# A change to a kernel

A Trainium2 kernel in Tile for eight cores. Each change is traced through the code before it is run; then its result is given, and at the end why.

## The inputs

From the reference program:

~~~python
kernel_name = 'mk_flamingo_gated_d1_seqx_r4_6cda47'
~~~

The reference program's inputs, by name, type and shape, before any split over the cores:

~~~text
x: bfloat16 [16, 256, 512]
ctx_2048: bfloat16 [16, 256, 512]
g_xattn: bfloat16 [1]
g_ffn: bfloat16 [1]
L0_xattn_time_decay: bfloat16 [512]
L0_xattn_time_first: bfloat16 [512]
L0_ffn_gate_w: bfloat16 [8, 512]
L0_ffn_wd: bfloat16 [8, 128, 512]
L0_ffn_bd: bfloat16 [8, 128]
L0_ffn_wu: bfloat16 [8, 512, 128]
L0_ffn_bu: bfloat16 [8, 512]
L0_ffn_ws_d: bfloat16 [128, 512]
L0_ffn_bs_d: bfloat16 [128]
L0_ffn_ws_u: bfloat16 [512, 128]
L0_ffn_bs_u: bfloat16 [512]
~~~

## The kernel

This version passes the check below.

~~~python
from concourse import mybir
from concourse.replica_groups import get_cc_xor_peer_info
BF = mybir.dt.bfloat16
F32 = mybir.dt.float32
ET = mybir.EngineType
ALU = mybir.AluOpType
ACT = mybir.ActivationFunctionType
AX = mybir.AxisListType
SHARD = ("core_a", "core_b", "hbm")
GROUPS = [list(range(8))]
LIFT = 30.0
def input_shard_spec():
    return {
        "x": (SHARD, None, None),
        "ctx_2048": (SHARD, None, None),
        "L0_ffn_wd": (SHARD, None, None),
        "L0_ffn_wu": (SHARD, None, None),
    }
def kernel(tc, ins, outs):
    nc = tc.nc
    V, S, P, T = nc.vector, nc.scalar, nc.gpsimd, nc.tensor
    out = outs[0]
    with (
        tc.sbuf_pool(name="const", bufs=1) as cp,
        tc.sbuf_pool(name="work", bufs=2) as wp,
        tc.psum_pool(name="ps", bufs=1) as pp,
    ):
        x_tok = cp.tile([128, 2, 2, 512], BF, name="x_tok")
        v_tok = cp.tile([128, 2, 2, 512], BF, name="v_tok")
        xr = ins["x"].rearrange("b (j p) c -> p b j c", p=128)
        vr = ins["ctx_2048"].rearrange("b (j p) c -> p b j c", p=128)
        sm = cp.tile([17, 128], BF, name="sm")
        gate8 = cp.tile([8, 512], BF, name="gate8")
        wd_n = cp.tile([128, 2, 512], BF, name="wd_n")
        wu_n = cp.tile([128, 2, 4, 128], BF, name="wu_n")
        brow = cp.tile([9, 512], BF, name="brow")
        gbc = cp.tile([128, 2], BF, name="gbc")
        r4 = lambda a: a.rearrange("(a p) -> a p", p=128)
        nc.sync.dma_start(out=x_tok[:, 0], in_=xr[:, 0])
        nc.scalar.dma_start(out=sm[0:4, :], in_=r4(ins["L0_xattn_time_first"]))
        nc.sync.dma_start(out=v_tok[:, 0], in_=vr[:, 0])
        nc.scalar.dma_start(out=sm[4:8, :], in_=r4(ins["L0_xattn_time_decay"]))
        nc.sync.dma_start(out=x_tok[:, 1], in_=xr[:, 1])
        nc.scalar.dma_start(out=gbc[:, 0:1], in_=ins["g_xattn"][:].partition_broadcast(128))
        nc.scalar.dma_start(out=gbc[:, 1:2], in_=ins["g_ffn"][:].partition_broadcast(128))
        nc.sync.dma_start(out=wd_n[:, 0], in_=ins["L0_ffn_wd"][0])
        nc.sync.dma_start(out=v_tok[:, 1], in_=vr[:, 1])
        nc.sync.dma_start(out=wu_n[:, 0], in_=ins["L0_ffn_wu"][0].rearrange("(a p) b -> p a b", p=128))
        nc.sync.dma_start(out=sm[8:16, :], in_=ins["L0_ffn_bd"][:])
        nc.sync.dma_start(out=sm[16:17, :], in_=r4(ins["L0_ffn_bs_d"]))
        nc.sync.dma_start(out=wd_n[:, 1], in_=ins["L0_ffn_ws_d"][:])
        nc.sync.dma_start(out=wu_n[:, 1], in_=ins["L0_ffn_ws_u"].rearrange("(a p) b -> p a b", p=128))
        nc.sync.dma_start(out=gate8[:], in_=ins["L0_ffn_gate_w"][:])
        nc.sync.dma_start(out=brow[0:8, :], in_=ins["L0_ffn_bu"][:])
        nc.sync.dma_start(out=brow[8:9, :], in_=ins["L0_ffn_bs_u"].rearrange("(a p) -> a p", a=1))
        epsc = cp.tile([128, 1], F32, name="epsc")
        identf = cp.tile([128, 128], F32, name="identf")
        identb = cp.tile([128, 128], BF, name="identb")
        onesb = cp.tile([128, 128], BF, name="onesb")
        onec = cp.tile([128, 1], F32, name="onec")
        tg = cp.tile([128, 2], F32, name="tg")
        c12 = cp.tile([128, 2, 4], F32, name="c12")
        wdec = cp.tile([128, 4], F32, name="wdec")
        st = cp.tile([128, 4, 6], F32, name="st")
        mv = cp.tile([128, 4, 2], F32, name="mv")
        rs1 = cp.tile([128, 4], F32, name="rs1")
        nm1 = cp.tile([128, 4], F32, name="nm1")
        o_t = cp.tile([128, 4, 512], BF, name="o_t")
        gath = cp.tile([128, 4, 8, 512], BF, name="gath")
        k_tok = cp.tile([128, 2, 2, 512], BF, name="k_tok")
        wsum = cp.tile([128, 2], F32, name="wsum")
        wjunk = cp.tile([128, 512], BF, name="wjunk")
        sjunk = cp.tile([128, 512], BF, name="sjunk")
        negm = cp.tile([128, 4], F32, name="negm")
        mhalf = cp.tile([128, 2], F32, name="mhalf")
        gT_b = cp.tile([128, 4, 8], BF, name="gT_b")
        wd_c = cp.tile([128, 2, 512], BF, name="wd_c")
        wmine = cp.tile([128, 2, 512], BF, name="wmine")
        wsh = cp.tile([128, 2, 512], BF, name="wsh")
        wall = cp.tile([128, 8, 1024], BF, name="wall")
        gateT = cp.tile([128, 4, 9], F32, name="gateT")
        gmean = cp.tile([128, 8], F32, name="gmean")
        bdT = cp.tile([128, 9], F32, name="bdT")
        eu = cp.tile([128, 4], F32, name="eu")
        tgh = cp.tile([128, 1], F32, name="tgh")
        tt, qq = [], []
        for b in range(2):
            sh = dict(EE=([128, 2, 4, 256], BF), vT=([128, 4, 256], BF), EV=([128, 2, 4, 256], BF),
                      Aa=([128, 4, 257], F32), Bb=([128, 4, 257], F32), M=([128, 4], F32), b12=([128, 2, 4], F32))
            tt.append({n: cp.tile(shape, dt, name=n + str(b)) for n, (shape, dt) in sh.items()})
        for q in range(4):
            sh = dict(num=([128, 4, 128], F32), den=([128, 4, 128], F32), x1T=([128, 4, 128], F32),
                      x1b=([128, 4, 128], BF), hT=([128, 4, 128], BF), lgT=([9, 128], F32), st2=([128, 6], F32),
                      mv2=([128, 2], F32), vv=([128, 1], F32), r2=([128, 1], F32), rbc=([128, 128], BF),
                      lg=([128, 8], F32), top=([128, 8], F32), dd=([128, 8], F32), mk=([128, 8], F32),
                      hs=([128, 1], F32), comb=([128, 9], BF), combT=([9, 128], BF))
            qq.append({n: cp.tile(shape, dt, name=n + "q" + str(q)) for n, (shape, dt) in sh.items()})
        def ln1_stats(b, j):
            V.bn_stats(st[:, 2 * b + j, :], x_tok[:, b, j, :])
        def ln1_aggr(b):
            sl = slice(2 * b, 2 * b + 2)
            for j in range(2):
                V.bn_aggr(mv[:, 2 * b + j, :], st[:, 2 * b + j, :])
            S.activation(rs1[:, sl], mv[:, sl, 1], ACT.Ln, bias=epsc[:])
            S.activation(rs1[:, sl], rs1[:, sl], ACT.Exp, scale=-0.5)
            P.tensor_scalar(negm[:, sl], mv[:, sl, 0], -1.0, 0.0, ALU.mult, ALU.add)
        def ln1_k(b, j):
            i = 2 * b + j
            if b == 0:
                V.tensor_scalar(k_tok[:, b, j, :], x_tok[:, b, j, :], mv[:, i, 0:1], rs1[:, i:i + 1],
                                ALU.subtract, ALU.mult)
            else:
                P.tensor_tensor(nm1[:, i:i + 1], negm[:, i:i + 1], rs1[:, i:i + 1], ALU.mult)
                P.tensor_scalar(k_tok[:, b, j, :], x_tok[:, b, j, :], rs1[:, i:i + 1], nm1[:, i:i + 1],
                                ALU.mult, ALU.add)
        def tr(src, b, h, name):
            ps = pp.tile([128, 2, 256], F32, name=name, tag="tr", bufs=3)
            for c2 in range(2):
                ct = 2 * h + c2
                for j in range(2):
                    T.matmul(ps[:, c2, j * 128:(j + 1) * 128], src[:, b, j, ct * 128:(ct + 1) * 128], identb[:],
                             start=True, stop=True)
            return ps
        def st_kt(b, h):
            tt[b]["kT", h] = tr(k_tok, b, h, "kT")
        def st_max(b, h):
            t, cs = tt[b], slice(2 * h, 2 * h + 2)
            V.tensor_reduce(t["M"][:, cs], t["kT", h][:], AX.X, ALU.max)
            V.tensor_tensor(t["b12"][:, :, cs], c12[:, :, cs],
                            t["M"][:, cs].unsqueeze(1).to_broadcast([128, 2, 2]), ALU.subtract)
        def st_exp(b, h, a, c2):
            t, ct = tt[b], 2 * h + c2
            S.activation(t["EE"][:, a, ct, :], t["kT", h][:, c2, :], ACT.Exp, bias=t["b12"][:, a, ct:ct + 1])
        def st_eu(b, ct):
            P.tensor_scalar(tt[b]["EE"][:, 1, ct, :], tt[b]["EE"][:, 0, ct, :], eu[:, ct:ct + 1], 0.0,
                            ALU.mult, ALU.add)
        def st_pv(b, h):
            tt[b]["pv", h] = tr(v_tok, b, h, "pv")
        def st_vT(b, h):
            S.copy(tt[b]["vT"][:, 2 * h:2 * h + 2, :], tt[b]["pv", h][:])
        wb = lambda ct: wdec[:, ct:ct + 1].to_broadcast([128, 256])
        def js(q):
            return slice((q % 2) * 128, (q % 2) * 128 + 128)
        def scan(buf, src, q):
            t, j = tt[q // 2], q % 2
            for ct in range(4):
                init = 0.0 if j == 0 else t[buf][:, ct, 128:129]
                V.tensor_tensor_scan(t[buf][:, ct, 1 + 128 * j:129 + 128 * j],
                                     wdec[:, ct:ct + 1].to_broadcast([128, 128]), src[:, ct, js(q)], init,
                                     ALU.mult, ALU.add)
        def st_scanB(q):
            t = tt[q // 2]
            scan("Bb", t["EE"][:, 0], q)
        def st_denadd(q):
            t = tt[q // 2]
            if q % 2 == 0:
                P.tensor_copy(t["Bb"][:, :, 0:1], t["EE"][:, 0, :, 0:1])
            P.tensor_tensor(qq[q]["den"][:], t["Bb"][:, :, js(q)], t["EE"][:, 1, :, js(q)], ALU.add)
        def st_EV(q, a, eng):
            t = tt[q // 2]
            eng.tensor_tensor(t["EV"][:, a, :, js(q)], t["EE"][:, a, :, js(q)], t["vT"][:, :, js(q)], ALU.mult)
        def st_scanA(q):
            scan("Aa", tt[q // 2]["EV"][:, 0], q)
        def st_numadd(q):
            t = tt[q // 2]
            if q % 2 == 0:
                P.tensor_copy(t["Aa"][:, :, 0:1], t["EV"][:, 0, :, 0:1])
            P.tensor_tensor(qq[q]["num"][:], t["Aa"][:, :, js(q)], t["EV"][:, 1, :, js(q)], ALU.add)
        def st_den(q):
            den = qq[q]["den"][:]
            S.activation(den, den, ACT.Ln)
            S.activation(den, den, ACT.Exp, scale=-1.0)
        def st_px(q):
            ps = pp.tile([128, 4, 128], F32, name="px", tag="tr", bufs=3)
            for ct in range(4):
                T.matmul(ps[:, ct, :], x_tok[:, q // 2, q % 2, ct * 128:(ct + 1) * 128], identb[:],
                         start=True, stop=True)
            qq[q]["px"] = ps
        def st_x1(q):
            t = qq[q]
            V.scalar_tensor_tensor(t["num"][:], t["num"][:], tg[:, 0:1], t["den"][:], ALU.mult, ALU.mult)
            V.tensor_tensor(t["x1T"][:], t["num"][:], t["px"][:], ALU.add)
        def st_x1b(q):
            P.tensor_copy(qq[q]["x1b"][:], qq[q]["x1T"][:])
        def st_wc(s):
            S.activation(wjunk[:], wd_n[:, s], ACT.Identity, scale=-1.0 / 512, accum_out=wsum[:, s:s + 1])
            P.tensor_scalar(wd_c[:, s], wd_n[:, s], 1.0, wsum[:, s:s + 1], ALU.mult, ALU.add)
        def st_wt(s):
            pw = pp.tile([128, 2, 512], BF, name="pw", tag="acc", bufs=2)
            for ct in range(4):
                T.transpose(pw[:, 1, ct * 128:(ct + 1) * 128], wu_n[:, s, ct], identb[:])
            for ct in range(4):
                T.transpose(pw[:, 0, ct * 128:(ct + 1) * 128], wd_c[:, s, ct * 128:(ct + 1) * 128], identb[:])
            return pw
        def st_gate():
            ps_g = pp.tile([128, 4, 8], F32, name="ps_g", tag="down", bufs=2)
            for ct in range(4):
                T.matmul(ps_g[:, ct, :], gate8[:, ct * 128:(ct + 1) * 128], identb[:8, :8], start=True, stop=True)
            S.copy(gT_b[:], ps_g[:])
            ps_m = pp.tile([128, 8], F32, name="ps_m", tag="small", bufs=1)
            for ct in range(4):
                T.matmul(ps_m[:], onesb[:], gT_b[:, ct, :], start=(ct == 0), stop=(ct == 3))
            S.activation(gmean[:], ps_m[:], ACT.Copy, scale=1.0 / 512)
            P.tensor_tensor(gateT[:, :, 1:9], gT_b[:], gmean[:].unsqueeze(1).to_broadcast([128, 4, 8]), ALU.subtract)
            ps_b = pp.tile([128, 9], F32, name="ps_b", tag="small", bufs=1)
            T.matmul(ps_b[:], sm[:], identb[:17, 8:17], start=True, stop=True)
            S.copy(bdT[:], ps_b[:])
        def r_logits(q):
            t = qq[q]
            t["ps_l"] = pp.tile([9, 128], F32, name="ps_l", tag="small", bufs=1)
            for ct in range(4):
                T.matmul(t["ps_l"][:], gateT[:, ct, :], t["x1T"][:, ct, :], start=(ct == 0), stop=(ct == 3))
            S.copy(t["lgT"][:], t["ps_l"][:])
        def r_tok(q):
            t = qq[q]
            t["ps_x"] = pp.tile([128, 512], BF, name="ps_x", tag="tr", bufs=3)
            for ct in range(4):
                T.transpose(t["ps_x"][:, ct * 128:(ct + 1) * 128], t["x1b"][:, ct, :], identb[:])
        def r_bn(q):
            t = qq[q]
            V.bn_stats(t["st2"][:], t["ps_x"][:])
            V.bn_aggr(t["mv2"][:], t["st2"][:])
        def r_pow(q):
            t = qq[q]
            P.tensor_scalar(t["vv"][:], t["mv2"][:, 1:2], 1e-5, 1.0, ALU.add, ALU.mult)
            P.tensor_tensor(t["r2"][:], t["vv"][:], mhalf[:, 0:1], ALU.pow)
        def r_top(q):
            t = qq[q]
            ps_t = pp.tile([128, 9], F32, name="ps_t", tag="small", bufs=1)
            T.matmul(ps_t[:], t["lgT"][:], identf[:9, :9], start=True, stop=True)
            V.tensor_copy(t["lg"][:], ps_t[:, 1:9])
            V.max(t["top"][:], t["lg"][:])
            V.tensor_scalar(t["hs"][:], t["top"][:, 0:1], t["top"][:, 1:2], -0.5, ALU.add, ALU.mult)
            V.tensor_scalar(t["mk"][:], t["lg"][:], t["top"][:, 1:2], tgh[:], ALU.is_ge, ALU.mult)
            V.tensor_scalar(t["dd"][:], t["lg"][:], t["hs"][:], None, ALU.add)
        def r_rbc(q):
            t = qq[q]
            ps_r = pp.tile([128, 128], F32, name="ps_r", tag="tr", bufs=3)
            T.matmul(ps_r[:], t["r2"][:].to_broadcast([128, 128]), identf[:], start=True, stop=True)
            S.copy(t["rbc"][:], ps_r[:])
        def r_h(q):
            t = qq[q]
            V.tensor_tensor(t["hT"][:], t["x1b"][:], t["rbc"][:].unsqueeze(1).to_broadcast([128, 4, 128]), ALU.mult)
        def r_comb(q):
            t = qq[q]
            S.activation(t["dd"][:], t["dd"][:], ACT.Tanh, scale=t["r2"][:])
            V.scalar_tensor_tensor(t["comb"][:, 0:8], t["dd"][:], 1.0, t["mk"][:], ALU.add, ALU.mult)
        def r_combT(q):
            t = qq[q]
            ps_c = pp.tile([9, 128], F32, name="ps_c", tag="small", bufs=1)
            T.matmul(ps_c[:], t["comb"][:], identb[:], start=True, stop=True)
            S.copy(t["combT"][:], ps_c[:])
        def w_down(e, ct):
            t = wall[:, e, :] if e < 8 else wsh[:].rearrange("p a f -> p (a f)")
            return t[:, ct * 128:(ct + 1) * 128]
        def w_up(e):
            return wall[:, e, 512:1024] if e < 8 else wsh[:, 1, :]
        GRP = [[0, 1, 2, 3], [4, 5, 6], [7, 8]]
        def f_res(q):
            t = qq[q]
            t["acc"] = pp.tile([128, 512], F32, name="acc", tag="acc", bufs=2)
            for ct in range(4):
                T.matmul(t["acc"][:, ct * 128:(ct + 1) * 128], t["x1b"][:, ct, :], identb[:],
                         start=(ct == 0), stop=False, skip_group_check=True)
        def f_bias(q):
            t = qq[q]
            T.matmul(t["acc"][:], t["combT"][:], brow[:], start=False, stop=False, skip_group_check=True)
        def f_down(q, g):
            t, es = qq[q], GRP[g]
            pd = pp.tile([128, 4, 128], F32, name="pd", tag="down", bufs=2)
            for i, e in enumerate(es):
                for ct in range(4):
                    T.matmul(pd[:, i, :], w_down(e, ct), t["hT"][:, ct, :], start=(ct == 0), stop=(ct == 3))
            t["g", g] = wp.tile([128, 4, 128], BF, name="g", bufs=3)
            for i, e in enumerate(es):
                S.activation(t["g", g][:, i, :], pd[:, i, :], ACT.Gelu, bias=bdT[:, e:e + 1])
        def f_pc(q, g):
            t = qq[q]
            t["pc", g] = pp.tile([128, 4, 128], F32, name="pc", tag="tr", bufs=3)
            for i, e in enumerate(GRP[g]):
                T.matmul(t["pc", g][:, i, :], t["comb"][:, e:e + 1].to_broadcast([128, 128]), identb[:],
                         start=True, stop=True)
        def f_gw(q, g):
            t, n = qq[q], len(GRP[g])
            t["gw", g] = wp.tile([128, 4, 128], BF, name="gw", bufs=3)
            V.tensor_tensor(t["gw", g][:, :n], t["g", g][:, :n], t["pc", g][:, :n], ALU.mult)
        def f_up(q, g):
            t = qq[q]
            for i, e in enumerate(GRP[g]):
                T.matmul(t["acc"][:], t["gw", g][:, i, :], w_up(e), start=False,
                         stop=(e == 8), skip_group_check=True)
        def f_out(q):
            S.copy(o_t[:, q, :], qq[q]["acc"][:])
        outr = out.rearrange("(r b) (j p) c -> p b j r c", r=8, p=128)
        def gather(q, cc):
            ov = outr[:, q // 2, q % 2]
            for arm in tc.SwitchCoreId([ET.Pool, ET.SP], n=128):
                rank = arm.logical % 8
                if rank != 0:
                    info = get_cc_xor_peer_info(arm.logical, rank)
                    cc.remote_dma(gath[:, q, rank, :], o_t[:, q, :], remote_sem=cc.sems[q], pid=info.peer_pid,
                                  routing_id=info.peer_routing_id, dma_engine_mask=info.peer_dma_mask)
                else:
                    nc.sync.dma_start(out=ov[:, 0, :], in_=o_t[:, q, :])
                    cc.wait_entry_barrier(synchronizes=[gath[:, q, 1:8, :]])
                    tot = sum(bin(get_cc_xor_peer_info(arm.logical ^ r, r).peer_dma_mask).count("1")
                              for r in range(1, 8))
                    cc.wait_inc(cc.sems[q], tot, acquire=[gath[:, q, 1:8, :]])
                    nc.sync.dma_start(out=ov[:, 1:8, :], in_=gath[:, q, 1:8, :])
        def warm(n):
            pwm = pp.tile([128, 512], F32, name="pwm", tag="acc", bufs=2)
            for _ in range(n):
                T.matmul(pwm[:], onesb[:], wm_b[:], start=True, stop=True)
        wm_b = cp.tile([128, 512], BF, name="wm_b")
        with tc.manual_schedule(engines={ET.DVE, ET.Activation, ET.PE, ET.Pool}):
            S.preload_act_table_set("natural_log_exp_and_others")
            V.memset(epsc[:], 1e-5)
            P.memset(identf[:], 1.0)
            P.affine_select(out=identf[:], in_=identf[:], compare_op=ALU.is_equal, fill=0.0, base=0,
                            pattern=[[-1, 128]], channel_multiplier=1)
            V.memset(onesb[:], 1.0)
            V.memset(wm_b[:], 0.0)
            V.memset(onec[:], 1.0)
            V.memset(mhalf[:], -0.5)
            V.memset(gateT[:, :, 0:1], 1.0)
            V.tensor_copy(identb[:], identf[:])
            ln1_stats(0, 0)
            ln1_stats(0, 1)
            ln1_aggr(0)
            ln1_stats(1, 0)
            ps_s = pp.tile([128, 8], F32, name="ps_s", tag="small", bufs=1)
            T.matmul(ps_s[:], sm[0:8, :], identb[:8, :8], start=True, stop=True)
            ln1_k(0, 0)
            V.tensor_scalar(c12[:, 0, :], ps_s[:, 0:4], 70.0, 0.0, ALU.min, ALU.max)
            ln1_k(0, 1)
            V.tensor_scalar(c12[:, 0, :], c12[:, 0, :], -1.0, LIFT, ALU.mult, ALU.add)
            V.tensor_scalar(eu[:], ps_s[:, 0:4], 70.0, None, ALU.min)
            V.tensor_tensor(c12[:, 1, :], eu[:], c12[:, 0, :], ALU.add)
            ln1_stats(1, 1)
            st_wc(0)
            S.activation(wdec[:], ps_s[:, 4:8], ACT.Exp)
            S.activation(wdec[:], wdec[:], ACT.Exp, scale=-1.0)
            S.activation(eu[:], eu[:], ACT.Exp)
            st_kt(0, 0)
            st_kt(0, 1)
            st_pv(0, 0)
            st_max(0, 0)
            st_max(0, 1)
            ln1_aggr(1)
            ln1_k(1, 0)
            ln1_k(1, 1)
            for h in range(2):
                for c2 in range(2):
                    st_exp(0, h, 0, c2)
            st_vT(0, 0)
            st_exp(0, 0, 1, 0)
            st_exp(0, 0, 1, 1)
            pw0 = st_wt(0)
            st_pv(0, 1)
            st_vT(0, 1)
            st_exp(0, 1, 1, 0)
            st_exp(0, 1, 1, 1)
            P.tensor_scalar(tg[:], gbc[:], 20.0, 1.0, ALU.min, ALU.mult)
            S.activation(tg[:], tg[:], ACT.Exp, scale=2.0)
            S.activation(tg[:], tg[:], ACT.Ln, bias=onec[:])
            S.activation(tg[:], tg[:], ACT.Exp, scale=-1.0)
            P.tensor_scalar(tg[:], tg[:], -2.0, 1.0, ALU.mult, ALU.add)
            P.tensor_scalar(tgh[:], tg[:, 1:2], 0.5, 0.0, ALU.mult, ALU.add)
            for t in qq:
                P.tensor_copy(t["comb"][:, 8:9], tg[:, 1:2])
            st_scanB(0)
            st_scanB(1)
            st_EV(0, 0, V)
            st_scanA(0)
            st_EV(0, 1, V)
            S.copy(wmine[:], pw0[:])
            st_denadd(0)
            st_numadd(0)
            with tc.collective(replica_groups=GROUPS, shared_outs=[wall[:]], sems=1) as cc:
                inc = cc.remote_dma_broadcast_einops(
                    wall[:], wmine[:].rearrange("p a f -> p (a f)"), remote_sem=cc.sems[0], repeat="R p f -> S p R f")
                cc.wait_inc(cc.sems[0], inc, acquire=[wall[:]])
            st_denadd(1)
            st_kt(1, 0)
            st_px(0)
            st_max(1, 0)
            st_kt(1, 1)
            st_max(1, 1)
            st_gate()
            st_den(0)
            st_exp(1, 0, 0, 0)
            st_exp(1, 0, 0, 1)
            st_x1(0)
            st_x1b(0)
            st_EV(1, 0, V)
            st_scanA(1)
            st_EV(1, 1, V)
            st_numadd(1)
            st_exp(1, 1, 0, 0)
            st_exp(1, 1, 0, 1)
            st_pv(1, 0)
            st_pv(1, 1)
            for ct in range(4):
                st_eu(1, ct)
            r_logits(0)
            r_tok(0)
            st_den(1)
            st_px(1)
            st_scanB(2)
            r_bn(0)
            r_pow(0)
            st_vT(1, 0)
            st_vT(1, 1)
            r_top(0)
            st_x1(1)
            st_x1b(1)
            st_denadd(2)
            st_scanB(3)
            st_denadd(3)
            f_res(0)
            st_wc(1)
            pw1 = st_wt(1)
            r_rbc(0)
            r_h(0)
            st_EV(2, 0, V)
            st_EV(2, 1, P)
            st_den(2)
            st_den(3)
            with tc.collective(replica_groups=GROUPS, shared_outs=[gath[:]], sems=4) as cc:
                S.preload_act_table_set("gelu_and_others")
                r_comb(0)
                f_down(0, 0)
                st_scanA(2)
                st_numadd(2)
                f_pc(0, 0)
                f_down(0, 1)
                r_logits(1)
                r_tok(1)
                r_bn(1)
                r_pow(1)
                f_gw(0, 0)
                r_top(1)
                f_up(0, 0)
                f_pc(0, 1)
                r_combT(0)
                S.copy(wsh[:], pw1[:])
                f_gw(0, 1)
                f_down(0, 2)
                f_pc(0, 2)
                r_rbc(1)
                r_h(1)
                f_bias(0)
                f_up(0, 1)
                f_gw(0, 2)
                r_comb(1)
                st_px(2)
                st_x1(2)
                st_x1b(2)
                f_res(1)
                f_down(1, 0)
                f_up(0, 2)
                f_out(0)
                st_EV(3, 0, V)
                st_EV(3, 1, P)
                st_scanA(3)
                st_numadd(3)
                def ffn(q, nxt, mid=None):
                    f_pc(q, 0)
                    f_down(q, 1)
                    if nxt:
                        r_logits(q + 1)
                        r_tok(q + 1)
                        r_bn(q + 1)
                        r_pow(q + 1)
                    f_gw(q, 0)
                    if nxt:
                        r_top(q + 1)
                    f_up(q, 0)
                    f_pc(q, 1)
                    r_combT(q)
                    f_gw(q, 1)
                    f_down(q, 2)
                    f_pc(q, 2)
                    if nxt:
                        r_rbc(q + 1)
                        r_h(q + 1)
                    f_bias(q)
                    f_up(q, 1)
                    f_gw(q, 2)
                    if nxt:
                        r_comb(q + 1)
                    if mid:
                        mid()
                    if nxt:
                        f_res(q + 1)
                        f_down(q + 1, 0)
                    f_up(q, 2)
                    f_out(q)
                def x1_last():
                    st_px(3)
                    st_x1(3)
                    st_x1b(3)
                ffn(1, True, x1_last)
                ffn(2, True)
                gather(0, cc)
                gather(1, cc)
                ffn(3, False)
                gather(2, cc)
                gather(3, cc)
~~~

## The check

Each version is built for the chip and then run in the instruction-level simulator with its race detector on. The run must end, and the outputs must be finite and agree with the reference within bounds. A version can fail by a data race, a semaphore race, a deadlock, NaN or inf, wrong values, a read of memory that it has not written, or a refusal by the build. The simulator fills memory that was never written with NaN and refuses most reads of bytes that still belong to an earlier tile. Tile gives a tile its slot at its first write; tiles of one tag take their slots in the order in which the code first writes them, while other ready work may be reordered; a deadlock over slots is found when the kernel is built.

## Change 1, to the kernel above

~~~diff
--- before.py
+++ after.py
@@ -44,13 +44,13 @@
         nc.scalar.dma_start(out=gbc[:, 0:1], in_=ins["g_xattn"][:].partition_broadcast(128))
         nc.scalar.dma_start(out=gbc[:, 1:2], in_=ins["g_ffn"][:].partition_broadcast(128))
         nc.sync.dma_start(out=wd_n[:, 0], in_=ins["L0_ffn_wd"][0])
+        nc.sync.dma_start(out=wu_n[:, 0], in_=ins["L0_ffn_wu"][0].rearrange("(a p) b -> p a b", p=128))
+        nc.sync.dma_start(out=gate8[:], in_=ins["L0_ffn_gate_w"][:])
+        nc.sync.dma_start(out=wd_n[:, 1], in_=ins["L0_ffn_ws_d"][:])
         nc.sync.dma_start(out=v_tok[:, 1], in_=vr[:, 1])
-        nc.sync.dma_start(out=wu_n[:, 0], in_=ins["L0_ffn_wu"][0].rearrange("(a p) b -> p a b", p=128))
+        nc.sync.dma_start(out=wu_n[:, 1], in_=ins["L0_ffn_ws_u"].rearrange("(a p) b -> p a b", p=128))
         nc.sync.dma_start(out=sm[8:16, :], in_=ins["L0_ffn_bd"][:])
         nc.sync.dma_start(out=sm[16:17, :], in_=r4(ins["L0_ffn_bs_d"]))
-        nc.sync.dma_start(out=wd_n[:, 1], in_=ins["L0_ffn_ws_d"][:])
-        nc.sync.dma_start(out=wu_n[:, 1], in_=ins["L0_ffn_ws_u"].rearrange("(a p) b -> p a b", p=128))
-        nc.sync.dma_start(out=gate8[:], in_=ins["L0_ffn_gate_w"][:])
         nc.sync.dma_start(out=brow[0:8, :], in_=ins["L0_ffn_bu"][:])
         nc.sync.dma_start(out=brow[8:9, :], in_=ins["L0_ffn_bs_u"].rearrange("(a p) -> a p", a=1))
         epsc = cp.tile([128, 1], F32, name="epsc")
@@ -170,6 +170,8 @@
             den = qq[q]["den"][:]
             S.activation(den, den, ACT.Ln)
             S.activation(den, den, ACT.Exp, scale=-1.0)
+        def st_recip(q):
+            V.reciprocal(qq[q]["den"][:], qq[q]["den"][:])
         def st_px(q):
             ps = pp.tile([128, 4, 128], F32, name="px", tag="tr", bufs=3)
             for ct in range(4):
@@ -192,16 +194,18 @@
             for ct in range(4):
                 T.transpose(pw[:, 0, ct * 128:(ct + 1) * 128], wd_c[:, s, ct * 128:(ct + 1) * 128], identb[:])
             return pw
-        def st_gate():
+        def st_gate1():
             ps_g = pp.tile([128, 4, 8], F32, name="ps_g", tag="down", bufs=2)
             for ct in range(4):
                 T.matmul(ps_g[:, ct, :], gate8[:, ct * 128:(ct + 1) * 128], identb[:8, :8], start=True, stop=True)
             S.copy(gT_b[:], ps_g[:])
+        def st_gate2():
             ps_m = pp.tile([128, 8], F32, name="ps_m", tag="small", bufs=1)
             for ct in range(4):
                 T.matmul(ps_m[:], onesb[:], gT_b[:, ct, :], start=(ct == 0), stop=(ct == 3))
             S.activation(gmean[:], ps_m[:], ACT.Copy, scale=1.0 / 512)
             P.tensor_tensor(gateT[:, :, 1:9], gT_b[:], gmean[:].unsqueeze(1).to_broadcast([128, 4, 8]), ALU.subtract)
+        def st_bdT():
             ps_b = pp.tile([128, 9], F32, name="ps_b", tag="small", bufs=1)
             T.matmul(ps_b[:], sm[:], identb[:17, 8:17], start=True, stop=True)
             S.copy(bdT[:], ps_b[:])
@@ -210,7 +214,8 @@
             t["ps_l"] = pp.tile([9, 128], F32, name="ps_l", tag="small", bufs=1)
             for ct in range(4):
                 T.matmul(t["ps_l"][:], gateT[:, ct, :], t["x1T"][:, ct, :], start=(ct == 0), stop=(ct == 3))
-            S.copy(t["lgT"][:], t["ps_l"][:])
+        def r_lgT(q):
+            S.copy(qq[q]["lgT"][:], qq[q]["ps_l"][:])
         def r_tok(q):
             t = qq[q]
             t["ps_x"] = pp.tile([128, 512], BF, name="ps_x", tag="tr", bufs=3)
@@ -336,7 +341,6 @@
             V.tensor_scalar(c12[:, 0, :], c12[:, 0, :], -1.0, LIFT, ALU.mult, ALU.add)
             V.tensor_scalar(eu[:], ps_s[:, 0:4], 70.0, None, ALU.min)
             V.tensor_tensor(c12[:, 1, :], eu[:], c12[:, 0, :], ALU.add)
-            ln1_stats(1, 1)
             st_wc(0)
             S.activation(wdec[:], ps_s[:, 4:8], ACT.Exp)
             S.activation(wdec[:], wdec[:], ACT.Exp, scale=-1.0)
@@ -346,106 +350,107 @@
             st_pv(0, 0)
             st_max(0, 0)
             st_max(0, 1)
+            ln1_stats(1, 1)
+            for h in range(2):
+                for c2 in range(2):
+                    st_exp(0, h, 0, c2)
             ln1_aggr(1)
             ln1_k(1, 0)
             ln1_k(1, 1)
+            st_vT(0, 0)
+            st_pv(0, 1)
+            st_vT(0, 1)
             for h in range(2):
                 for c2 in range(2):
-                    st_exp(0, h, 0, c2)
-            st_vT(0, 0)
-            st_exp(0, 0, 1, 0)
-            st_exp(0, 0, 1, 1)
-            pw0 = st_wt(0)
-            st_pv(0, 1)
-            st_vT(0, 1)
-            st_exp(0, 1, 1, 0)
-            st_exp(0, 1, 1, 1)
+                    st_exp(0, h, 1, c2)
             P.tensor_scalar(tg[:], gbc[:], 20.0, 1.0, ALU.min, ALU.mult)
             S.activation(tg[:], tg[:], ACT.Exp, scale=2.0)
             S.activation(tg[:], tg[:], ACT.Ln, bias=onec[:])
             S.activation(tg[:], tg[:], ACT.Exp, scale=-1.0)
-            P.tensor_scalar(tg[:], tg[:], -2.0, 1.0, ALU.mult, ALU.add)
-            P.tensor_scalar(tgh[:], tg[:, 1:2], 0.5, 0.0, ALU.mult, ALU.add)
-            for t in qq:
-                P.tensor_copy(t["comb"][:, 8:9], tg[:, 1:2])
+            pw0 = st_wt(0)
+            S.copy(wmine[:], pw0[:])
             st_scanB(0)
             st_scanB(1)
             st_EV(0, 0, V)
             st_scanA(0)
             st_EV(0, 1, V)
-            S.copy(wmine[:], pw0[:])
             st_denadd(0)
+            P.tensor_scalar(tg[:], tg[:], -2.0, 1.0, ALU.mult, ALU.add)
+            P.tensor_scalar(tgh[:], tg[:, 1:2], 0.5, 0.0, ALU.mult, ALU.add)
             st_numadd(0)
+            st_gate1()
+            st_kt(1, 0)
+            st_kt(1, 1)
+            st_max(1, 0)
+            st_max(1, 1)
+            st_den(0)
+            st_px(0)
+            st_gate2()
+            st_x1(0)
+            st_exp(1, 0, 0, 0)
+            st_exp(1, 0, 0, 1)
+            st_exp(1, 1, 0, 0)
+            st_exp(1, 1, 0, 1)
             with tc.collective(replica_groups=GROUPS, shared_outs=[wall[:]], sems=1) as cc:
                 inc = cc.remote_dma_broadcast_einops(
                     wall[:], wmine[:].rearrange("p a f -> p (a f)"), remote_sem=cc.sems[0], repeat="R p f -> S p R f")
                 cc.wait_inc(cc.sems[0], inc, acquire=[wall[:]])
             st_denadd(1)
-            st_kt(1, 0)
-            st_px(0)
-            st_max(1, 0)
-            st_kt(1, 1)
-            st_max(1, 1)
-            st_gate()
-            st_den(0)
-            st_exp(1, 0, 0, 0)
-            st_exp(1, 0, 0, 1)
-            st_x1(0)
             st_x1b(0)
+            st_pv(1, 0)
             st_EV(1, 0, V)
             st_scanA(1)
             st_EV(1, 1, V)
-            st_numadd(1)
-            st_exp(1, 1, 0, 0)
-            st_exp(1, 1, 0, 1)
-            st_pv(1, 0)
-            st_pv(1, 1)
-            for ct in range(4):
-                st_eu(1, ct)
             r_logits(0)
+            r_lgT(0)
             r_tok(0)
             st_den(1)
-            st_px(1)
-            st_scanB(2)
+            st_pv(1, 1)
             r_bn(0)
             r_pow(0)
+            st_numadd(1)
             st_vT(1, 0)
             st_vT(1, 1)
             r_top(0)
-            st_x1(1)
-            st_x1b(1)
-            st_denadd(2)
-            st_scanB(3)
-            st_denadd(3)
-            f_res(0)
-            st_wc(1)
-            pw1 = st_wt(1)
+            for ct in range(4):
+                st_eu(1, ct)
+            st_px(1)
+            st_scanB(2)
             r_rbc(0)
             r_h(0)
-            st_EV(2, 0, V)
-            st_EV(2, 1, P)
+            f_res(0)
+            st_x1(1)
+            st_denadd(2)
+            st_x1b(1)
+            st_wc(1)
             st_den(2)
-            st_den(3)
             with tc.collective(replica_groups=GROUPS, shared_outs=[gath[:]], sems=4) as cc:
                 S.preload_act_table_set("gelu_and_others")
                 r_comb(0)
                 f_down(0, 0)
+                f_pc(0, 0)
+                r_combT(0)
+                st_bdT()
+                pw1 = st_wt(1)
+                f_down(0, 1)
+                st_EV(2, 0, V)
+                st_EV(2, 1, P)
                 st_scanA(2)
                 st_numadd(2)
-                f_pc(0, 0)
-                f_down(0, 1)
+                for t in qq:
+                    P.tensor_copy(t["comb"][:, 8:9], tg[:, 1:2])
+                f_gw(0, 0)
                 r_logits(1)
+                r_lgT(1)
                 r_tok(1)
                 r_bn(1)
                 r_pow(1)
-                f_gw(0, 0)
-                r_top(1)
+                f_pc(0, 1)
                 f_up(0, 0)
-                f_pc(0, 1)
-                r_combT(0)
                 S.copy(wsh[:], pw1[:])
                 f_gw(0, 1)
                 f_down(0, 2)
+                r_top(1)
                 f_pc(0, 2)
                 r_rbc(1)
                 r_h(1)
@@ -454,8 +459,10 @@
                 f_gw(0, 2)
                 r_comb(1)
                 st_px(2)
+                st_scanB(3)
                 st_x1(2)
                 st_x1b(2)
+                st_denadd(3)
                 f_res(1)
                 f_down(1, 0)
                 f_up(0, 2)
@@ -464,22 +471,25 @@
                 st_EV(3, 1, P)
                 st_scanA(3)
                 st_numadd(3)
-                def ffn(q, nxt, mid=None):
+                def ffn(q, nxt, mid=None, mid2=None):
                     f_pc(q, 0)
+                    r_combT(q)
                     f_down(q, 1)
+                    f_gw(q, 0)
+                    if mid2:
+                        mid2()
                     if nxt:
                         r_logits(q + 1)
+                        r_lgT(q + 1)
                         r_tok(q + 1)
                         r_bn(q + 1)
                         r_pow(q + 1)
-                    f_gw(q, 0)
+                    f_pc(q, 1)
+                    f_up(q, 0)
+                    f_gw(q, 1)
+                    f_down(q, 2)
                     if nxt:
                         r_top(q + 1)
-                    f_up(q, 0)
-                    f_pc(q, 1)
-                    r_combT(q)
-                    f_gw(q, 1)
-                    f_down(q, 2)
                     f_pc(q, 2)
                     if nxt:
                         r_rbc(q + 1)
@@ -500,10 +510,10 @@
                     st_px(3)
                     st_x1(3)
                     st_x1b(3)
-                ffn(1, True, x1_last)
-                ffn(2, True)
+                ffn(1, True, x1_last, lambda: st_recip(3))
                 gather(0, cc)
                 gather(1, cc)
+                ffn(2, True)
+                gather(2, cc)
                 ffn(3, False)
-                gather(2, cc)
                 gather(3, cc)
~~~

### Trace

1. Diff in order.
 - Loads: SP-queue DMAs for `wu_n`, `gate8`, `wd_n[:, 1]`, `sm` reordered; same shapes and bytes.
 - New `st_recip(q)`: VectorE reciprocal in place on `den`.
 - `st_gate` split into `st_gate1` (PSUM tag "down", `gT_b`), `st_gate2` (tag "small", `gmean`, `gateT`), `st_bdT` (tag "small", `bdT`).
 - `r_logits` loses its copy; `r_lgT` holds it.
 - Prologue: `ln1_stats(1, 1)`, exps, `st_vT`, `pw0`, `wmine` copy and `tg` operations reordered; the `comb[:, 8:9]` copies leave this place.
 - Middle: `st_gate1`, kT of b=1, `st_den(0)`, `st_gate2`, `st_x1(0)` go ahead of the first collective; `st_scanB(3)`, `st_denadd(3)`, `st_den(3)` leave, as does `pw1`.
 - Second collective: `f_pc(0, 0)`, `r_combT(0)`, `st_bdT()`, `pw1`, `f_down(0, 1)`, then EV(2), then the `comb[:, 8:9]` copies.
 - `ffn`: `r_combT` goes up, `mid2` added, `r_top` goes down; the gathers are interleaved with the ffn calls.

2. Loads. Every destination is still written once, in lines ahead of the compute. A consumer waits on its own DMA through Tile's tracked dependence, so the SP order changes only arrival time.

3. Tag "tr", 3 slots, in the prologue. Is a slot free for `pv(0,1)`? First writes run kT00, kT01, pv00, filling all three. In the new order `st_pv(0, 1)` comes before `st_exp(0, 0, 1, c2)`, so kT00 and kT01 are still wanted by ScalarE operations that stand after `st_vT(0, 1)`. However `st_vT(0, 0)` stands earlier in the ScalarE order and is the only reader of pv00, so pv00 is released. Slots come from a free pool, so `pv(0,1)` takes that one. A strict rotation would make it wait for kT00, which would close a cycle, but the allocation is from the free slots. No deadlock is shown here.

4. Tag "tr", later. kT10 and kT11 follow once the a=1 exps have released kT00 and kT01, and px(0) takes the slot that `st_vT(0, 1)` frees. pv10 needs kT10, released by `st_exp(1, 0, 0, *)`, which is earlier. ps_x(0) can take kT11's or px(0)'s slot; pv11 the other. px(1) can take pv10's slot after `st_vT(1, 0)` or ps_x(0)'s after `r_bn(0)`. ps_r(0) and pc(0,0) follow with earlier releases. That holds.

5. Tag "small", one slot. ps_s is last read by `S.activation(wdec[:], ps_s[:, 4:8], ACT.Exp)`, before ps_m. ps_m is read by the `gmean` activation; ps_l(0) by `r_lgT(0)`; ps_t(0) by `V.tensor_copy(t["lg"]...)`; ps_c(0) by the `combT` copy; then ps_b. Each reader precedes the next first write. Tag "acc": pw0 is copied to `wmine`, acc(0) and pw1 occupy two slots, and `S.copy(wsh[:], pw1[:])` precedes `f_res(1)`. This closes.

6. `den` for q=2 and q=3. `st_denadd(2)` then `st_den(2)` stand before the gelu table set is preloaded. For q=3, `st_denadd(3)` precedes `ffn(1, ...)`, where `mid2` runs `st_recip(3)`, and `x1_last` reads `den` after it. The reciprocal is SBUF to SBUF in fp32 on VectorE, which is legal, and every value inverts once.

7. `bdT`: who writes it before its first read? Its only writer is `S.copy(bdT[:], ps_b[:])` inside `st_bdT`. The old `st_gate()` did that far ahead of the second collective. The new listing is
 `r_comb(0)`, `f_down(0, 0)`, `f_pc(0, 0)`, `r_combT(0)`, `st_bdT()`.
 `f_down(0, 0)` has GRP[0] = [0, 1, 2, 3]; its four operations are `S.activation(t["g", g][:, i, :], pd[:, i, :], ACT.Gelu, bias=bdT[:, e:e + 1])` for e = 0, 1, 2, 3. They read [128, 1] columns 0 to 3 of `bdT`. Both they and the copy run on ScalarE, an engine under `manual_schedule`, in the written order. The Trainium skill gives ScalarE a strict FIFO queue, so the copy cannot run ahead of those reads. Tile orders the later write after the read; it cannot make a read depend on a write that comes later. The first Gelu therefore reads a `bdT` that nothing has written.

8. Does any other line fill `bdT`? It is allocated as `bdT = cp.tile([128, 9], F32, name="bdT")` with no memset and no DMA. Nothing else writes that name. The read at e = 0 is certain on every schedule.

9. `comb[:, 8:9]`, same question. `r_comb(0)` writes only `t["comb"][:, 0:8]`. `r_combT(0)` runs `T.matmul(ps_c[:], t["comb"][:], identb[:], ...)`, which reads all nine columns. The writer of column 8, `P.tensor_copy(t["comb"][:, 8:9], tg[:, 1:2])`, now stands after `st_numadd(2)`, behind that matmul. For q=0 the read comes first in the code, so Tile holds the Pool copy after it as a write after a read. Column 8 of q=0 is unwritten there. For q = 1 to 3, `r_combT(q)` is inside `ffn` and comes after the copies, so those are fine. `f_pc(0, 0)` reads only columns 0 to 3.

10. Remaining places. The `tg` chain finishes before `st_x1(0)`: the `ALU.mult, ALU.add` step on Pool precedes `st_numadd(0)`. `gateT` is complete before `r_logits(0)`, since `st_gate2` precedes it. `lgT(q)` is written before `r_top(q)`. `gather(0)` and `gather(1)` come after `ffn(1)`, when `o_t[:, 0]` and `o_t[:, 1]` are written; `gather(2)` after `ffn(2)`; `gather(3)` after `ffn(3)`. Wait counts and semaphores per q are unchanged.

11. Weighing. Two certain reads precede their only writers: the Gelu bias `bdT[:, 0:1]` in `f_down(0, 0)`, and column 8 of `comb` in `r_combT(0)`. Neither depends on timing. The `bdT` read stands first in the code. NaN further on would only be a consequence. The forecast is failure by a read of memory never written.

Verdict before the run: it reads memory that it has not written, or goes out of bounds (chance of passing: 2 in 100).

### Result

The version read memory that it had not written, or went out of bounds.

~~~text
concourse.bass_interp.WorkerFailure: Worker process crashed during simulation: 1 (exit code 1), 2 (exit code 1), 4 (exit code 1), 5 (exit code 1), 6 (exit code 1), 7 (exit code 1), 8 (exit code 1)
Worker 1 raised RuntimeError: Attempt to read data for sbuf tensor bdT_155 (id: 40) accessed memory that's uninitialized
(The other workers' errors are in this exception's `raised`, and on stderr.)
~~~

## Trying a fix

Step 7 found this fault: the message's `bdT_155` is `bdT`, whose columns the Gelu of `f_down(0, 0)` reads ahead of `st_bdT()`. Step 9's column 8 of `comb`, read in `r_combT(0)`, is the same slip. Both writers must precede `f_down(0, 0)`.

~~~diff
--- before.py
+++ after.py
@@ -428,8 +428,10 @@
                 S.preload_act_table_set("gelu_and_others")
                 r_comb(0)
+                st_bdT()
+                for t in qq:
+                    P.tensor_copy(t["comb"][:, 8:9], tg[:, 1:2])
                 f_down(0, 0)
                 f_pc(0, 0)
                 r_combT(0)
-                st_bdT()
                 pw1 = st_wt(1)
                 f_down(0, 1)
@@ -438,6 +440,4 @@
                 st_scanA(2)
                 st_numadd(2)
-                for t in qq:
-                    P.tensor_copy(t["comb"][:, 8:9], tg[:, 1:2])
                 f_gw(0, 0)
                 r_logits(1)
~~~

Both writers now precede their readers in the code. The one "small" slot goes from `ps_t` to `ps_b` to `ps_c`: `r_top(0)` frees `ps_t` earlier on VectorE, and the `bdT` copy frees `ps_b`. The Pool copies need only `tg`, which is final. No space is added. What remains is a second fault hidden by the first, in the reordered gathers; none shows in the code, so a pass is likely. Chance of passing: 88 in 100.

The patched version passed the check.

The pass confirms that a full run completes once both writers come early; it was not run on a chip. The patch cures both faults and gives up only the late places of `st_bdT()` and the copies. "Both writers must precede `f_down(0, 0)`" is too strong: the `comb` copies need only precede `r_combT(0)`. `st_bdT()` could also stand before `r_comb(0)`. No run tested either move alone, so the need for the `comb` move rests on the code and not on a run.

## Why change 1 failed

Tile takes dependences from the order of the code, so a read cannot wait for a later write. Before the change `st_gate()`, ahead of the second collective, filled the bias tile, and the column copies stood ahead of the first collective.

A chip would be harmed too: with no checker the Gelu biases would be whatever bytes lay in SBUF, and the q=0 results of experts 0 to 3 would follow from them.

The trace in hindsight. The forecast was right. Steps 7 and 8 decided it.

Step 4 states three slot ties as fixed that the code does not force, none bearing on the result. "kT10 and kT11 follow once the a=1 exps have released kT00 and kT01": `st_vT(0, 1)` frees a slot before those exps, so kT10 needs none of them. "px(0) takes the slot that `st_vT(0, 1)` frees": kT10 is first written before px(0) and can take that slot, so px(0) is not tied to it. "pv10 needs kT10": px(0)'s slot, freed by `st_x1(0)`, serves as well.

Step 3's free-slot reading is supported, since the build reached simulation. Step 9's second fault is real by the code but was masked in the failing run; the patched version removes it together with the first. Its passing run also bears out `st_recip(3)` and the reordered gathers in the simulator.

To carry over. When writes are moved, whether as parts of a split helper or as single lines, list each buffer they write and find the first reader of each in the new order, including bias operands and whole-tile matmul operands such as `comb[:]`.
